# Rescheduling the index-row refresh on the vector engine and the table rounding on the scalar engine around the first block's lookups

A Trainium2 kernel in raw Bass, reviewed for correctness before it was run.

## The reference

~~~python
import numpy as np
import jax
import jax.numpy as jnp
def _softmax(x, axis=-1):
    return jax.nn.softmax(x, axis=axis)
def _gelu(x):
    return jax.nn.gelu(x, approximate=True)
def _silu(x):
    return jax.nn.silu(x)
def _sigmoid(x):
    return jax.nn.sigmoid(x)
def _layernorm(x, axis=-1, eps=1e-05):
    m = jnp.mean(x, axis=axis, keepdims=True)
    v = jnp.var(x, axis=axis, keepdims=True)
    return (x - m) / jnp.sqrt(v + eps)
def _scatter_add(tgt, idx, src, axis=0):
    return tgt.at[idx].add(src)
def _segment_sum(src, seg, n):
    return jax.ops.segment_sum(src, seg, n)
kernel_name = 'mk_dlrm_tower_d1_rec_r8_3367c5'
def setup_inputs(seed: int=0):
    np.random.seed(seed)
    _w = jnp.asarray
    def _rec_inputs():
        import jax
        import jax.numpy as jnp
        _tk = jax.random.key(seed)
        dense_ctx = jax.random.normal(jax.random.fold_in(_tk, 190), (2048, 16), jnp.float32)
        ids = jnp.stack([jax.random.randint(jax.random.fold_in(_tk, 200 + f), (2048,), 0, v, jnp.int32) for f, v in enumerate([1250, 12500, 12500, 1000, 1000, 1000, 125000, 1000, 1250, 12500, 12500, 1250, 12500, 1000, 1250, 1250, 1250, 12500, 12500, 1000, 1000, 1000, 1250, 12500, 1250, 1250, 1250, 1250, 1250, 1000, 1250, 1250])], axis=1)
        tbl_0 = 0.05 * jax.random.normal(jax.random.fold_in(_tk, 500 + 0), (1250, 128), jnp.float32)
        tbl_1 = 0.05 * jax.random.normal(jax.random.fold_in(_tk, 500 + 1), (12500, 128), jnp.float32)
        tbl_2 = 0.05 * jax.random.normal(jax.random.fold_in(_tk, 500 + 2), (12500, 128), jnp.float32)
        tbl_3 = 0.05 * jax.random.normal(jax.random.fold_in(_tk, 500 + 3), (1000, 128), jnp.float32)
        tbl_4 = 0.05 * jax.random.normal(jax.random.fold_in(_tk, 500 + 4), (1000, 128), jnp.float32)
        tbl_5 = 0.05 * jax.random.normal(jax.random.fold_in(_tk, 500 + 5), (1000, 128), jnp.float32)
        tbl_6 = 0.05 * jax.random.normal(jax.random.fold_in(_tk, 500 + 6), (125000, 128), jnp.float32)
        tbl_7 = 0.05 * jax.random.normal(jax.random.fold_in(_tk, 500 + 7), (1000, 128), jnp.float32)
        tbl_8 = 0.05 * jax.random.normal(jax.random.fold_in(_tk, 500 + 8), (1250, 128), jnp.float32)
        tbl_9 = 0.05 * jax.random.normal(jax.random.fold_in(_tk, 500 + 9), (12500, 128), jnp.float32)
        tbl_10 = 0.05 * jax.random.normal(jax.random.fold_in(_tk, 500 + 10), (12500, 128), jnp.float32)
        tbl_11 = 0.05 * jax.random.normal(jax.random.fold_in(_tk, 500 + 11), (1250, 128), jnp.float32)
        tbl_12 = 0.05 * jax.random.normal(jax.random.fold_in(_tk, 500 + 12), (12500, 128), jnp.float32)
        tbl_13 = 0.05 * jax.random.normal(jax.random.fold_in(_tk, 500 + 13), (1000, 128), jnp.float32)
        tbl_14 = 0.05 * jax.random.normal(jax.random.fold_in(_tk, 500 + 14), (1250, 128), jnp.float32)
        tbl_15 = 0.05 * jax.random.normal(jax.random.fold_in(_tk, 500 + 15), (1250, 128), jnp.float32)
        tbl_16 = 0.05 * jax.random.normal(jax.random.fold_in(_tk, 500 + 16), (1250, 128), jnp.float32)
        tbl_17 = 0.05 * jax.random.normal(jax.random.fold_in(_tk, 500 + 17), (12500, 128), jnp.float32)
        tbl_18 = 0.05 * jax.random.normal(jax.random.fold_in(_tk, 500 + 18), (12500, 128), jnp.float32)
        tbl_19 = 0.05 * jax.random.normal(jax.random.fold_in(_tk, 500 + 19), (1000, 128), jnp.float32)
        tbl_20 = 0.05 * jax.random.normal(jax.random.fold_in(_tk, 500 + 20), (1000, 128), jnp.float32)
        tbl_21 = 0.05 * jax.random.normal(jax.random.fold_in(_tk, 500 + 21), (1000, 128), jnp.float32)
        tbl_22 = 0.05 * jax.random.normal(jax.random.fold_in(_tk, 500 + 22), (1250, 128), jnp.float32)
        tbl_23 = 0.05 * jax.random.normal(jax.random.fold_in(_tk, 500 + 23), (12500, 128), jnp.float32)
        tbl_24 = 0.05 * jax.random.normal(jax.random.fold_in(_tk, 500 + 24), (1250, 128), jnp.float32)
        tbl_25 = 0.05 * jax.random.normal(jax.random.fold_in(_tk, 500 + 25), (1250, 128), jnp.float32)
        tbl_26 = 0.05 * jax.random.normal(jax.random.fold_in(_tk, 500 + 26), (1250, 128), jnp.float32)
        tbl_27 = 0.05 * jax.random.normal(jax.random.fold_in(_tk, 500 + 27), (1250, 128), jnp.float32)
        tbl_28 = 0.05 * jax.random.normal(jax.random.fold_in(_tk, 500 + 28), (1250, 128), jnp.float32)
        tbl_29 = 0.05 * jax.random.normal(jax.random.fold_in(_tk, 500 + 29), (1000, 128), jnp.float32)
        tbl_30 = 0.05 * jax.random.normal(jax.random.fold_in(_tk, 500 + 30), (1250, 128), jnp.float32)
        tbl_31 = 0.05 * jax.random.normal(jax.random.fold_in(_tk, 500 + 31), (1250, 128), jnp.float32)
        _rk = jax.random.fold_in(_tk, 7)
        W_top1 = 0.0441942 * jax.random.normal(jax.random.fold_in(_tk, 801), (512, 512), jnp.float32)
        W_top2 = 0.0441942 * jax.random.normal(jax.random.fold_in(_tk, 802), (512, 256), jnp.float32)
        W_top3 = 0.0625 * jax.random.normal(jax.random.fold_in(_tk, 803), (256, 1), jnp.float32)
        b_top1 = jnp.zeros((512,), jnp.float32)
        b_top2 = jnp.zeros((256,), jnp.float32)
        return (dense_ctx, ids, tbl_0, tbl_1, tbl_2, tbl_3, tbl_4, tbl_5, tbl_6, tbl_7, tbl_8, tbl_9, tbl_10, tbl_11, tbl_12, tbl_13, tbl_14, tbl_15, tbl_16, tbl_17, tbl_18, tbl_19, tbl_20, tbl_21, tbl_22, tbl_23, tbl_24, tbl_25, tbl_26, tbl_27, tbl_28, tbl_29, tbl_30, tbl_31, W_top1, b_top1, W_top2, b_top2, W_top3)
    dense_ctx, ids, tbl_0, tbl_1, tbl_2, tbl_3, tbl_4, tbl_5, tbl_6, tbl_7, tbl_8, tbl_9, tbl_10, tbl_11, tbl_12, tbl_13, tbl_14, tbl_15, tbl_16, tbl_17, tbl_18, tbl_19, tbl_20, tbl_21, tbl_22, tbl_23, tbl_24, tbl_25, tbl_26, tbl_27, tbl_28, tbl_29, tbl_30, tbl_31, W_top1, b_top1, W_top2, b_top2, W_top3 = _rec_inputs()
    def _L0_rec_setup():
        import jax, jax.numpy as jnp
        import numpy as np
        N_FEATS = 32
        EMBED_D = 128
        BATCH = 2048
        SELF_INTERACTION = False
        key = jax.random.key(seed)
        x = jax.random.normal(key, (BATCH, N_FEATS, EMBED_D), dtype=jnp.float32)
        return {'x': x}
    _L0_rec_all = _L0_rec_setup()
    _L0_rec_in = {k: v for k, v in _L0_rec_all.items() if k in ()}
    del _L0_rec_all
    return {'dense_ctx': dense_ctx, 'ids': ids, 'tbl_0': tbl_0, 'tbl_1': tbl_1, 'tbl_2': tbl_2, 'tbl_3': tbl_3, 'tbl_4': tbl_4, 'tbl_5': tbl_5, 'tbl_6': tbl_6, 'tbl_7': tbl_7, 'tbl_8': tbl_8, 'tbl_9': tbl_9, 'tbl_10': tbl_10, 'tbl_11': tbl_11, 'tbl_12': tbl_12, 'tbl_13': tbl_13, 'tbl_14': tbl_14, 'tbl_15': tbl_15, 'tbl_16': tbl_16, 'tbl_17': tbl_17, 'tbl_18': tbl_18, 'tbl_19': tbl_19, 'tbl_20': tbl_20, 'tbl_21': tbl_21, 'tbl_22': tbl_22, 'tbl_23': tbl_23, 'tbl_24': tbl_24, 'tbl_25': tbl_25, 'tbl_26': tbl_26, 'tbl_27': tbl_27, 'tbl_28': tbl_28, 'tbl_29': tbl_29, 'tbl_30': tbl_30, 'tbl_31': tbl_31, 'W_top1': W_top1, 'b_top1': b_top1, 'W_top2': W_top2, 'b_top2': b_top2, 'W_top3': W_top3}
def reference(dense_ctx, ids, tbl_0, tbl_1, tbl_2, tbl_3, tbl_4, tbl_5, tbl_6, tbl_7, tbl_8, tbl_9, tbl_10, tbl_11, tbl_12, tbl_13, tbl_14, tbl_15, tbl_16, tbl_17, tbl_18, tbl_19, tbl_20, tbl_21, tbl_22, tbl_23, tbl_24, tbl_25, tbl_26, tbl_27, tbl_28, tbl_29, tbl_30, tbl_31, W_top1, b_top1, W_top2, b_top2, W_top3):
    import jax
    import jax.numpy as jnp
    def _L0_rec_ref(x):
        import jax, jax.numpy as jnp
        import numpy as np
        N_FEATS = 32
        EMBED_D = 128
        BATCH = 2048
        SELF_INTERACTION = False
        B, N, D = x.shape
        dot = jnp.einsum('bnd,bmd->bnm', x, x)
        k = 0 if SELF_INTERACTION else 1
        iu, ju = jnp.triu_indices(N, k=k)
        flat = dot[:, iu, ju]
        return flat
    e = jnp.stack([tbl_0[ids[:, 0]], tbl_1[ids[:, 1]], tbl_2[ids[:, 2]], tbl_3[ids[:, 3]], tbl_4[ids[:, 4]], tbl_5[ids[:, 5]], tbl_6[ids[:, 6]], tbl_7[ids[:, 7]], tbl_8[ids[:, 8]], tbl_9[ids[:, 9]], tbl_10[ids[:, 10]], tbl_11[ids[:, 11]], tbl_12[ids[:, 12]], tbl_13[ids[:, 13]], tbl_14[ids[:, 14]], tbl_15[ids[:, 15]], tbl_16[ids[:, 16]], tbl_17[ids[:, 17]], tbl_18[ids[:, 18]], tbl_19[ids[:, 19]], tbl_20[ids[:, 20]], tbl_21[ids[:, 21]], tbl_22[ids[:, 22]], tbl_23[ids[:, 23]], tbl_24[ids[:, 24]], tbl_25[ids[:, 25]], tbl_26[ids[:, 26]], tbl_27[ids[:, 27]], tbl_28[ids[:, 28]], tbl_29[ids[:, 29]], tbl_30[ids[:, 30]], tbl_31[ids[:, 31]]], axis=1)
    z = _L0_rec_ref(e)
    z = z.reshape(z.shape[0], -1)
    h = jnp.concatenate([z, dense_ctx], axis=1)
    h = jnp.maximum(h @ W_top1 + b_top1, 0.0)
    h = jnp.maximum(h @ W_top2 + b_top2, 0.0)
    y = h @ W_top3
    return y
_drawn_inputs = setup_inputs
def setup_inputs(seed=0):
    import zlib
    import numpy as np
    out = dict(_drawn_inputs(seed))
    spreads = {'b_top1': (0.0, 0.1), 'b_top2': (0.0, 0.1)}
    factors = {}
    for name, (base, spread) in spreads.items():
        noise = np.random.default_rng([zlib.crc32(name.encode()), seed]).standard_normal(out[name].shape)
        drawn = base * np.exp(spread * noise) if base else spread * noise
        out[name] = jnp.asarray(drawn.astype(out[name].dtype))
    for name, factor in factors.items():
        out[name] = (out[name] * factor).astype(out[name].dtype)
    return out
~~~

## The kernel before

This version passed the check below.

~~~python
from contextlib import ExitStack
import concourse.bass as bass
from concourse import mybir
F32 = mybir.dt.float32
F16 = mybir.dt.float16
F32R = mybir.dt.float32r
I32 = mybir.dt.int32
ALU = mybir.AluOpType
ACT = mybir.ActivationFunctionType
P = 128
BATCH = 2048
FEATS = 32
DENSE = 16
TILES = BATCH // P
BLOCK_TILES = 2
BLOCKS = TILES // BLOCK_TILES
BS = BLOCK_TILES * P
LAST = BLOCKS - 1
FIRST_TILE = slice(0, P)
SECOND_TILE = slice(P, BS)
GROUP = 4
LOOKED = (3, 4, 5, 7, 13, 19, 20, 21, 29, 0)
CHUNKS = (8,) * 9 + (10,)
RP = 125
MAX_CHUNKS = max(CHUNKS)
GATHERED = tuple(f for f in range(FEATS) if f not in LOOKED)
ORDER = GATHERED + LOOKED
NG = len(GATHERED)
NL = len(LOOKED)
RING = 3
RAW = 3
FIRST_TURNS = 4
GROUPS = -(-NG // GROUP)
CHUNK_AT = [sum(CHUNKS[:j]) for j in range(NL + 1)]
SLOT_CHUNKS = [max(CHUNKS[j::RING]) for j in range(RING)]
SLOT_AT = [sum(SLOT_CHUNKS[:j]) for j in range(RING + 1)]
ALIKE = [(j, j + CHUNKS.count(CHUNKS[j])) for j in range(NL) if j == 0 or CHUNKS[j] != CHUNKS[j - 1]]
LOOKED_BANKS = -(-NL // 2)
QUADS = 4
QT = P // QUADS
PLANES = 6
WHOLE = ((0, 32, 26, 6, 0),
         (1, 32, 20, 6, 0),
         (2, 32, 0, 6, 0),
         (3, 32, 6, 2, 0))
ON_TOP = ((0, 1, 1, 1, 5),
          (1, 8, 2, 6, 0),
          (2, 20, 14, 6, 0),
          (3, 14, 8, 6, 0))
DENSE_AT = (3, 16, 2)
H1 = 512
H2 = 256
C1 = H1 // P
C2 = H2 // P
SECOND_TURNS = C1 - (GROUPS - FIRST_TURNS)
assert SECOND_TURNS + 4 == GROUPS
DMA = 16
def group(g):
    return range(g * GROUP, min((g + 1) * GROUP, NG))
def turns_after_lookup(j):
    return [j // 2] if j % 2 == 1 and j // 2 < FIRST_TURNS else []
def turns_after_chunk(c):
    return ((0, FIRST_TURNS + c),) if FIRST_TURNS + c < GROUPS else ((1, FIRST_TURNS + c - GROUPS),)
def build(nc, ids, lookup_ids, lookup_counts, row_counts, first_rows, tables, dense, eye, w1, b1, w2, b2, w3, out):
    with ExitStack() as ctx:
        def sb(name, shape, dt=F32):
            return ctx.enter_context(nc.sbuf_tensor(name, shape, dt))
        def pb(name, shape):
            return ctx.enter_context(nc.psum_tensor(name, shape, F32))
        def sem(name):
            return ctx.enter_context(nc.semaphore(name))
        ids_sb = sb("ids_sb", [P, TILES, FEATS], I32)
        counts_sb = sb("counts_sb", [P, 2, FEATS])
        rows_all = sb("rows_all", [P, TILES, FEATS], I32)
        rows = [sb(f"rows{h}", [P, FEATS], I32) for h in range(2)]
        gathered = sb("gathered", [P, 2, NG, P])
        lookup_counts_sb = sb("lookup_counts_sb", [BLOCKS * NL, 2])
        lookup_row = sb("lookup_row", [BLOCKS * NL, BS], F16)
        lookup_rows = nc.dram_tensor("lookup_rows", (BLOCKS, NL * BS), F16).ap()
        row_sb = sb("row_sb", [P, NL, BS], F16)
        first_rows_sb = sb("first_rows_sb", [P, len(ALIKE)])
        onehot = sb("onehot", [P, SLOT_AT[RING], BS], F32R)
        high = sb("high", [P, CHUNK_AT[NL] * P], F32R)
        low = sb("low", [P, CHUNK_AT[NL] * P], F32R)
        embT = sb("embT", [P, BS, FEATS])
        pairs = sb("pairs", [P, PLANES, BS])
        lookup_sb = pairs[0:BLOCKS * NL, 0, :].bitcast(I32)
        lookup_wrapped = pairs[0:BLOCKS * NL, 1, :]
        wrapped = pairs[:, 2:4, :].rearrange("p r b -> p (r b)").rearrange("p (t f) -> p t f", f=FEATS)
        eye_sb = sb("eye_sb", [P, P])
        w1_place = sb("w1_place", [P, RAW * MAX_CHUNKS * P])
        w1_sb = w1_place[:, 0:PLANES * H1].rearrange("p (r n) -> p r n", r=PLANES)
        raw = w1_place[0:RP].rearrange("p (s n) -> p s n", s=RAW)
        w2_sb = sb("w2_sb", [P, C1, H2])
        w3_sb = sb("w3_sb", [P, C2])
        b1_sb = sb("b1_sb", [P, C1])
        b2_sb = sb("b2_sb", [P, C2])
        h1T = sb("h1T", [P, C1, BS])
        h2T = sb("h2T", [P, C2, BS])
        y_sb = sb("y_sb", [P, TILES])
        dots = pb("dots", [P, QT, FEATS])
        trans = [pb(f"trans{k}", [P, GROUP, P]) for k in range(2)]
        hidden = [pb(f"hidden{k}", [P, H1]) for k in range(2)]
        looked = [pb(f"looked{k}", [P, 2, BS]) for k in range(2)]
        y_ps = hidden[0][:, BS:BS + BLOCK_TILES]
        ids_loaded = sem("ids_loaded")
        lookup_ids_loaded = sem("lookup_ids_loaded")
        index_step = sem("index_step")
        rows_ready = sem("rows_ready")
        lookup_step = sem("lookup_step")
        lookup_stored = sem("lookup_stored")
        row_loaded = sem("row_loaded")
        rows_shifted = sem("rows_shifted")
        first_rows_loaded = sem("first_rows_loaded")
        raw_loaded = [sem(f"raw_loaded{k}") for k in range(RAW)]
        high_done = sem("high_done")
        low_done = sem("low_done")
        onehot_ready = sem("onehot_ready")
        lookups = sem("lookups")
        looked_free = sem("looked_free")
        admitted = sem("admitted")
        eye_loaded = sem("eye_loaded")
        dense_in = sem("dense_in")
        weights_loaded = sem("weights_loaded")
        got = [[sem(f"got{h}_{q}") for q in range(GROUPS)] for h in range(2)]
        turned = sem("turned")
        trans_free = sem("trans_free")
        dotted = sem("dotted")
        whole_dve = sem("whole_dve")
        whole_act = sem("whole_act")
        pairs_dve = sem("pairs_dve")
        pairs_act = sem("pairs_act")
        layer_out = sem("layer_out")
        relu_done = sem("relu_done")
        y_out = sem("y_out")
        y_moved = sem("y_moved")
        stored = sem("stored")
        def move_dots(copy, h, quads, parts):
            for s in quads:
                for c, n, m, cols, r in parts:
                    inst = copy(
                        pairs[32 * c:32 * c + n, r:r + cols, h * P + s * QT:h * P + (s + 1) * QT].rearrange(
                            "p r t -> p t r"),
                        dots[32 * s:32 * s + n, :, m:m + cols])
            return inst
        block = ctx.enter_context(nc.Block())
        @block.sync
        def _(sp):
            sp.dma_start(ids_sb[:], ids.rearrange("(p t) f -> p t f", t=TILES)).then_inc(ids_loaded, DMA)
            sp.dma_start(lookup_sb, lookup_ids).then_inc(lookup_ids_loaded, DMA)
            for j, f in enumerate(LOOKED):
                if j >= RAW:
                    sp.wait_ge(low_done, j - RAW + 1)
                src = tables[f].rearrange("(p c) d -> p (c d)", c=CHUNKS[j])
                for p0, p1 in ((0, RP // 16 * 16), (RP // 16 * 16, RP)):
                    sp.dma_start(raw[p0:p1, j % RAW, 0:CHUNKS[j] * P], src[p0:p1, :]).then_inc(raw_loaded[j % RAW], DMA)
            sp.wait_ge(low_done, NL)
            for dst, src in ((w1_sb, w1), (w2_sb[:], w2), (w3_sb[:], w3), (b1_sb[:], b1), (b2_sb[:], b2)):
                sp.dma_start(dst, src).then_inc(weights_loaded, DMA)
            def load_dense(k):
                sp.wait_ge(dotted, 2 * k + 1)
                c, n, r = DENSE_AT
                sp.dma_start(pairs[32 * c + n:32 * c + n + DENSE, r:r + 1, :], dense[bass.ds(k, 1), :, :].rearrange(
                    "o f b -> f o b")).then_inc(dense_in, DMA)
            with sp.Fori(0, LAST) as k:
                sp.wait_ge(onehot_ready, NL * (k + 1))
                sp.dma_start(row_sb[:], lookup_rows[bass.ds(k + 1, 1), :].broadcast_to([P, NL * BS]).rearrange(
                    "p (j b) -> p j b", j=NL)).then_inc(row_loaded, DMA)
                load_dense(k)
            load_dense(LAST)
            sp.wait_ge(y_moved, BLOCKS + 1)
            sp.dma_start(out.rearrange("(p t) o -> p (t o)", t=TILES), y_sb[:]).then_inc(stored, DMA)
            sp.wait_ge(stored, DMA)
        @block.gpsimd
        def _(pool):
            def one_block(k, first):
                for h in range(BLOCK_TILES):
                    pool.wait_ge(rows_ready, 2 * k + (h + 1))
                    pool.sem_inc(admitted)
                    for q in range(GROUPS):
                        if not first:
                            pool.wait_ge(turned, 2 * GROUPS * (k - 1) + (GROUPS * h + q + 1))
                            pool.sem_inc(admitted)
                        for g in group(q):
                            f = GATHERED[g]
                            nc.gpsimd.indirect_dma_start(
                                out=gathered[:, h, g, :], out_offset=None, in_=tables[f],
                                in_offset=bass.IndirectOffsetOnAxis(ap=rows[h][:, f:f + 1], axis=0),
                            ).then_inc(got[h][q], DMA)
            one_block(0, True)
            with pool.Fori(1, BLOCKS) as k:
                one_block(k, False)
        @block.vector
        def _(dve):
            dve.sem_inc(y_moved)
            step = 0
            def tile_rows(step, t0, t1):
                nrows, last = (counts_sb[:, n:n + 1, :].broadcast_to([P, t1 - t0, FEATS]) for n in range(2))
                nc.vector.scalar_tensor_tensor(wrapped[:, t0:t1], ids_sb[:, t0:t1], 0.0, nrows, ALU.is_lt,
                                               ALU.mult).then_inc(index_step, 1)
                dve.wait_ge(index_step, step + 1)
                nc.vector.tensor_tensor(wrapped[:, t0:t1], wrapped[:, t0:t1], ids_sb[:, t0:t1],
                                        ALU.add).then_inc(index_step, 1)
                dve.wait_ge(index_step, step + 2)
                nc.vector.scalar_tensor_tensor(rows_all[:, t0:t1], wrapped[:, t0:t1], 0.0, last, ALU.max,
                                               ALU.min).then_inc(index_step, 1)
                dve.wait_ge(index_step, step + 3)
            dve.wait_ge(ids_loaded, 2 * DMA)
            tile_rows(0, 0, 2)
            for h in range(2):
                nc.vector.tensor_copy(rows[h][:], rows_all[:, h, :]).then_inc(rows_ready, 1)
            dve.wait_ge(lookup_ids_loaded, 2 * DMA)
            nc.vector.tensor_scalar(lookup_wrapped, lookup_sb, 0.0, lookup_counts_sb[:, 0:1], ALU.is_lt,
                                    ALU.mult).then_inc(lookup_step, 1)
            dve.wait_ge(lookup_step, 1)
            nc.vector.tensor_tensor(lookup_wrapped, lookup_wrapped, lookup_sb, ALU.add).then_inc(lookup_step, 1)
            dve.wait_ge(lookup_step, 2)
            nc.vector.tensor_scalar(lookup_row[:], lookup_wrapped, 0.0, lookup_counts_sb[:, 1:2], ALU.max,
                                    ALU.min).then_inc(lookup_step, 1)
            tile_rows(3, 2, TILES)
            dve.wait_ge(lookup_step, 3)
            nc.vector.memset(pairs[96:P, 2:PLANES, :], 0.0).then_inc(pairs_dve, 1)
            def split_low(j):
                dve.wait_ge(high_done, j + 1)
                part = slice(CHUNK_AT[j] * P, CHUNK_AT[j + 1] * P)
                nc.vector.tensor_tensor(low[0:RP, part], raw[:, j % RAW, 0:CHUNKS[j] * P],
                                        high[0:RP, part].bitcast(F32), ALU.subtract).then_inc(low_done, 1)
            def make_onehot(j):
                for c in range(CHUNKS[j]):
                    inst = nc.vector.tensor_scalar(onehot[0:RP, SLOT_AT[j % RING] + c, :], row_sb[0:RP, j, :],
                                                   float(c), None, ALU.is_equal)
                inst.then_inc(onehot_ready, 1)
            def next_rows(k, h):
                dve.wait_ge(turned, 2 * GROUPS * k + GROUPS * (h + 1))
                nc.vector.tensor_copy(rows[h][:], rows_all[:, bass.ds(2 * k + (2 + h), 1), :].rearrange(
                    "p o f -> p (o f)")).then_inc(rows_ready, 1)
            def other_onehots(k):
                for j in range(RING, NL):
                    dve.wait_ge(lookups, NL * k + (j - RING + 1))
                    make_onehot(j)
            def first_onehots(k, after_lookups=True):
                dve.wait_ge(row_loaded, DMA * (k + 1))
                for n, (j0, j1) in enumerate(ALIKE):
                    inst = nc.vector.tensor_scalar(row_sb[:, j0:j1, :], row_sb[:, j0:j1, :],
                                                   first_rows_sb[:, n:n + 1], None, ALU.subtract)
                inst.then_inc(rows_shifted, 1)
                dve.wait_ge(rows_shifted, k + 1)
                if after_lookups:
                    dve.wait_ge(lookups, NL * k)
                for j in range(RING):
                    make_onehot(j)
            def move_dots_of(k, h):
                dve.wait_ge(dotted, 2 * k + (h + 1))
                move_dots(nc.vector.tensor_copy, h, (0, 1), WHOLE).then_inc(whole_dve, 1)
                dve.wait_ge(whole_dve, 2 * k + (h + 1))
                move_dots(nc.vector.tensor_copy, h, (0, 1), ON_TOP).then_inc(pairs_dve, 1)
            def move_results(k):
                dve.wait_ge(y_out, k + 1)
                nc.vector.tensor_copy(y_sb[:, bass.ds(2 * k, 2)], y_ps).then_inc(y_moved, 1)
            for j in range(RING):
                split_low(j)
            dve.wait_ge(first_rows_loaded, DMA)
            first_onehots(0, False)
            for j in range(RING, NL):
                split_low(j)
                dve.wait_ge(lookups, j - RING + 1)
                make_onehot(j)
            next_rows(0, 0)
            first_onehots(1)
            move_dots_of(0, 0)
            next_rows(0, 1)
            move_dots_of(0, 1)
            with dve.Fori(1, LAST) as k:
                other_onehots(k)
                next_rows(k, 0)
                first_onehots(k + 1)
                move_dots_of(k, 0)
                next_rows(k, 1)
                move_results(k - 1)
                move_dots_of(k, 1)
            other_onehots(LAST)
            move_dots_of(LAST, 0)
            move_results(LAST - 1)
            move_dots_of(LAST, 1)
            move_results(LAST)
        @block.scalar
        def _(act):
            act.dma_start(counts_sb[:], row_counts).then_inc(ids_loaded, DMA)
            act.dma_start(lookup_counts_sb[:], lookup_counts).then_inc(lookup_ids_loaded, DMA)
            act.dma_start(first_rows_sb[:], first_rows).then_inc(first_rows_loaded, DMA)
            act.dma_start(eye_sb[:], eye).then_inc(eye_loaded, DMA)
            act.sem_inc(pairs_act)
            act.sem_inc(trans_free, 2)
            act.sem_inc(looked_free, 2)
            for j in range(NL):
                if j == 1:
                    act.wait_ge(lookup_step, 3)
                    act.dma_start(lookup_rows.rearrange("k (j b) -> (k j) b", j=NL),
                                  lookup_row[:]).then_inc(lookup_stored, DMA)
                act.wait_ge(raw_loaded[j % RAW], 2 * DMA * (j // RAW + 1))
                nc.scalar.copy(high[0:RP, CHUNK_AT[j] * P:CHUNK_AT[j + 1] * P],
                               raw[:, j % RAW, 0:CHUNKS[j] * P]).then_inc(high_done, 1)
                if j == 2:
                    act.wait_ge(lookup_stored, DMA)
                    act.dma_start(row_sb[:], lookup_rows[0:1, :].broadcast_to([P, NL * BS]).rearrange(
                        "p (j b) -> p j b", j=NL)).then_inc(row_loaded, DMA)
            def move_turned(k, h, g):
                act.wait_ge(turned, 2 * GROUPS * k + (GROUPS * h + g + 1))
                places = group(g)
                nc.scalar.copy(
                    embT[:, h * P:(h + 1) * P, places[0]:places[-1] + 1].rearrange("p b f -> p f b"),
                    trans[g % 2][:, 0:len(places), :]).then_inc(trans_free, 1)
            def lookups_and_turns(k):
                for j in range(NL):
                    if j % 2 == 1 or j == NL - 1:
                        first = j // 2 * 2
                        act.wait_ge(lookups, NL * k + (j + 1))
                        nc.scalar.copy(embT[:, :, NG + first:NG + j + 1].rearrange("p b f -> p f b"),
                                       looked[j // 2 % 2][:, 0:j + 1 - first, :]).then_inc(looked_free, 1)
                    for g in turns_after_lookup(j):
                        move_turned(k, 0, g)
            def relu(rnd, u, cols=slice(0, BS)):
                c, (dst, bias) = (u, (h1T, b1_sb)) if u < C1 else (u - C1, (h2T, b2_sb))
                act.wait_ge(layer_out, (C1 + C2) * rnd + (u + 1))
                nc.scalar.activation(dst[:, c, cols], hidden[u % 2][:, cols], ACT.Relu,
                                     bias=bias[:, c:c + 1]).then_inc(relu_done, 1)
            def move_dots_of(k, h):
                act.wait_ge(dotted, 2 * k + (h + 1))
                move_dots(nc.scalar.copy, h, (2, 3), WHOLE).then_inc(whole_act, 1)
                act.wait_ge(whole_act, 2 * k + (h + 1))
                move_dots(nc.scalar.copy, h, (2, 3), ON_TOP).then_inc(pairs_act, 1)
            def layers_and_turns(k):
                for c in range(C1):
                    relu(k - 1, c)
                    for h, g in turns_after_chunk(c):
                        move_turned(k, h, g)
                move_dots_of(k, 0)
                move_turned(k, 1, SECOND_TURNS)
                relu(k - 1, C1)
                move_turned(k, 1, SECOND_TURNS + 1)
                relu(k - 1, C1 + 1)
                move_turned(k, 1, SECOND_TURNS + 2)
            lookups_and_turns(0)
            for g in range(FIRST_TURNS, GROUPS):
                move_turned(0, 0, g)
            move_dots_of(0, 0)
            for g in range(GROUPS):
                move_turned(0, 1, g)
            move_dots_of(0, 1)
            act.wait_ge(weights_loaded, 5 * DMA)
            with act.Fori(1, LAST) as k:
                lookups_and_turns(k)
                layers_and_turns(k)
                move_turned(k, 1, GROUPS - 1)
                move_dots_of(k, 1)
            lookups_and_turns(LAST)
            layers_and_turns(LAST)
            for c in range(C1):
                relu(LAST, c, FIRST_TILE)
                if c == C1 - 2:
                    move_turned(LAST, 1, GROUPS - 1)
            move_dots_of(LAST, 1)
            for c in range(C2):
                relu(LAST, C1 + c, FIRST_TILE)
            for u in range(C1 + C2):
                relu(BLOCKS, u, SECOND_TILE)
        @block.tensor
        def _(pe):
            pe.wait_ge(eye_loaded, DMA)
            def look_up(k, j):
                bank, half = j // 2 % 2, j % 2
                if half == 0:
                    pe.wait_ge(looked_free, LOOKED_BANKS * k + (j // 2 + 1 + (LOOKED_BANKS % 2 if j == 0 else 0)))
                pe.wait_ge(onehot_ready, NL * k + (j + 1))
                for c in range(CHUNKS[j]):
                    at = (CHUNK_AT[j] + c) * P
                    for part in (high, low):
                        inst = nc.tensor.matmul(looked[bank][:, half, :], part[0:RP, at:at + P],
                                                onehot[0:RP, SLOT_AT[j % RING] + c, :],
                                                start=(c == 0 and part is high),
                                                stop=(c == CHUNKS[j] - 1 and part is low))
                inst.then_inc(lookups, 1)
            def turn(k, h, g):
                pe.wait_ge(got[h][g], len(group(g)) * DMA * (k + 1))
                pe.wait_ge(trans_free, 2 * GROUPS * k + (GROUPS * h + g + 1))
                for j, place in enumerate(group(g)):
                    inst = nc.tensor.transpose(trans[g % 2][:, j, :], gathered[:, h, place, :], eye_sb[:])
                inst.then_inc(turned, 1)
            def dot(k, h):
                pe.wait_ge(looked_free, LOOKED_BANKS * k + (LOOKED_BANKS + 2))
                pe.wait_ge(trans_free, 2 * GROUPS * k + (GROUPS * (h + 1) + 2))
                pe.wait_ge(pairs_dve, 2 * k + (h + 1))
                pe.wait_ge(pairs_act, 2 * k + (h + 1))
                for t in range(QT):
                    for s in range(QUADS):
                        e = embT[:, h * P + s * QT + t, :]
                        inst = nc.tensor.matmul(dots[32 * s:32 * s + 32, t, :], e, e, start=True, stop=True)
                inst.then_inc(dotted, 1)
            def layer1(rnd, c, cols=slice(0, BS)):
                if c >= 2:
                    pe.wait_ge(relu_done, (C1 + C2) * rnd + (c - 1))
                for r in range(PLANES):
                    inst = nc.tensor.matmul(hidden[c % 2][:, cols], w1_sb[:, r, c * P:(c + 1) * P],
                                            pairs[:, r, cols], start=(r == 0), stop=(r == PLANES - 1))
                inst.then_inc(layer_out, 1)
            def layer2(rnd, c, cols=slice(0, BS)):
                pe.wait_ge(relu_done, (C1 + C2) * rnd + C1)
                for r in range(C1):
                    inst = nc.tensor.matmul(hidden[c % 2][:, cols], w2_sb[:, r, c * P:(c + 1) * P],
                                            h1T[:, r, cols], start=(r == 0), stop=(r == C1 - 1))
                inst.then_inc(layer_out, 1)
            def layer3(rnd):
                pe.wait_ge(relu_done, (C1 + C2) * (rnd + 1))
                for h in range(BLOCK_TILES):
                    for r in range(C2):
                        inst = nc.tensor.matmul(y_ps[:, h:h + 1], h2T[:, r, h * P:(h + 1) * P], w3_sb[:, r:r + 1],
                                                start=(r == 0), stop=(r == C2 - 1))
                inst.then_inc(y_out, 1)
            def wait_pairs(tiles, blocks):
                pe.wait_ge(pairs_dve, tiles + 1)
                pe.wait_ge(pairs_act, tiles + 1)
                pe.wait_ge(dense_in, DMA * blocks)
            for j in range(NL):
                pe.wait_ge(low_done, j + 1)
                look_up(0, j)
                for g in turns_after_lookup(j):
                    turn(0, 0, g)
            for g in range(FIRST_TURNS, GROUPS):
                turn(0, 0, g)
            dot(0, 0)
            for g in range(GROUPS):
                turn(0, 1, g)
            dot(0, 1)
            look_up(1, 0)
            pe.wait_ge(weights_loaded, 5 * DMA)
            def block_before(k):
                for j in range(1, NL):
                    look_up(k, j)
                    for g in turns_after_lookup(j):
                        turn(k, 0, g)
                wait_pairs(2 * k, k)
                pe.wait_ge(y_moved, k)
                for c in range(C1):
                    layer1(k - 1, c)
                    for h, g in turns_after_chunk(c):
                        turn(k, h, g)
                dot(k, 0)
                turn(k, 1, SECOND_TURNS)
                layer2(k - 1, 0)
                turn(k, 1, SECOND_TURNS + 1)
                layer2(k - 1, 1)
                turn(k, 1, SECOND_TURNS + 2)
            with pe.Fori(1, LAST) as k:
                block_before(k)
                turn(k, 1, GROUPS - 1)
                look_up(k + 1, 0)
                layer3(k - 1)
                dot(k, 1)
            block_before(LAST)
            layer3(LAST - 1)
            wait_pairs(TILES - 1, BLOCKS)
            pe.wait_ge(y_moved, BLOCKS)
            for c in range(C1):
                layer1(LAST, c, FIRST_TILE)
                if c == C1 - 2:
                    turn(LAST, 1, GROUPS - 1)
            dot(LAST, 1)
            for c in range(C2):
                layer2(LAST, c, FIRST_TILE)
            wait_pairs(TILES, BLOCKS)
            pe.wait_ge(relu_done, (C1 + C2) * BLOCKS)
            for c in range(C1):
                layer1(BLOCKS, c, SECOND_TILE)
            for c in range(C2):
                layer2(BLOCKS, c, SECOND_TILE)
            layer3(BLOCKS)
def pair_rows():
    import numpy as np
    lies = {}
    for c, n, m, cols, r in WHOLE + ON_TOP:
        for row in range(n):
            for col in range(cols):
                lies[32 * c + row, r + col] = (row, m + col)
    where = {f: n for n, f in enumerate(ORDER)}
    first = {}
    for at, pair in lies.items():
        first.setdefault(frozenset(pair), at)
    place = np.full((P, PLANES), -1)
    at = 0
    for a in range(FEATS):
        for b in range(a + 1, FEATS):
            place[first[frozenset((where[a], where[b]))]] = at
            at += 1
    c, n, r = DENSE_AT
    place[32 * c + n:32 * c + n + DENSE, r] = at + np.arange(DENSE)
    return place
def kernel(**inputs):
    import concourse.bacc as bacc
    import numpy as np
    from concourse.bass_utils import run_bass_kernel_spmd
    tables = [np.ascontiguousarray(inputs[f"tbl_{f}"]) for f in range(FEATS)]
    w_top1 = np.asarray(inputs["W_top1"])
    counts = np.array([t.shape[0] for t in tables], np.float32)
    arrays = {
        "ids": np.ascontiguousarray(inputs["ids"]),
        "lookup_ids": np.ascontiguousarray(
            np.asarray(inputs["ids"])[:, LOOKED].reshape(P, BLOCKS, BLOCK_TILES, NL).transpose(1, 3, 2, 0)
        ).reshape(BLOCKS * NL, BS),
        "lookup_counts": np.tile(np.stack([counts, counts - 1], 1)[list(LOOKED)], (BLOCKS, 1)),
        "first_rows": np.arange(P, dtype=np.float32)[:, None] * np.array([CHUNKS[j] for j, _ in ALIKE], np.float32),
        "row_counts": np.ascontiguousarray(np.broadcast_to(np.stack([counts, counts - 1]), (P, 2, FEATS))),
        "dense": np.ascontiguousarray(
            np.asarray(inputs["dense_ctx"]).reshape(P, BLOCKS, BLOCK_TILES, DENSE).transpose(1, 3, 2, 0)
        ).reshape(BLOCKS, DENSE, BS),
        "eye": np.eye(P, dtype=np.float32),
        "w1": np.ascontiguousarray(np.pad(w_top1, ((0, 1), (0, 0)))[pair_rows()]),
        "b1": np.ascontiguousarray(np.asarray(inputs["b_top1"]).reshape(C1, P).T),
        "w2": np.ascontiguousarray(np.asarray(inputs["W_top2"]).reshape(C1, P, H2).transpose(1, 0, 2)),
        "b2": np.ascontiguousarray(np.asarray(inputs["b_top2"]).reshape(C2, P).T),
        "w3": np.ascontiguousarray(np.asarray(inputs["W_top3"]).reshape(C2, P).T),
    }
    for f, table in enumerate(tables):
        arrays[f"tbl_{f}"] = table
    nc = bacc.Bacc("TRN2", target_bir_lowering=False, num_devices=1)
    ap = {n: nc.dram_tensor(n, a.shape, mybir.dt.from_np(a.dtype), kind="ExternalInput").ap()
          for n, a in arrays.items()}
    out = nc.dram_tensor("y", (BATCH, 1), F32, kind="ExternalOutput").ap()
    build(nc, ap["ids"], ap["lookup_ids"], ap["lookup_counts"], ap["row_counts"], ap["first_rows"],
          [ap[f"tbl_{f}"] for f in range(FEATS)], ap["dense"], ap["eye"],
          ap["w1"], ap["b1"], ap["w2"], ap["b2"], ap["w3"], out)
    return run_bass_kernel_spmd(nc, [arrays], core_ids=[0]).results[0]["y"]
~~~

## The change

The row indices for the next block are refreshed as soon as the gathers that read them have landed, instead of after all their transposes. The second tile's refresh moves behind that tile's dot moves. On the scalar engine only the first four lookup tables are rounded up front; the other six are rounded one per lookup step of the first block, four tables ahead, so lookup results and turned groups leave PSUM earlier during start-up.

~~~diff
--- before.py
+++ after.py
@@ -230,9 +230,10 @@
                     inst = nc.vector.tensor_scalar(onehot[0:RP, SLOT_AT[j % RING] + c, :], row_sb[0:RP, j, :],
                                                    float(c), None, ALU.is_equal)
                 inst.then_inc(onehot_ready, 1)
             def next_rows(k, h):
-                dve.wait_ge(turned, 2 * GROUPS * k + GROUPS * (h + 1))
+                for q in range(GROUPS):
+                    dve.wait_ge(got[h][q], len(group(q)) * DMA * (k + 1))
                 nc.vector.tensor_copy(rows[h][:], rows_all[:, bass.ds(2 * k + (2 + h), 1), :].rearrange(
                     "p o f -> p (o f)")).then_inc(rows_ready, 1)
             def other_onehots(k):
                 for j in range(RING, NL):
@@ -267,18 +268,18 @@
                 make_onehot(j)
             next_rows(0, 0)
             first_onehots(1)
             move_dots_of(0, 0)
+            move_dots_of(0, 1)
             next_rows(0, 1)
-            move_dots_of(0, 1)
             with dve.Fori(1, LAST) as k:
                 other_onehots(k)
                 next_rows(k, 0)
                 first_onehots(k + 1)
                 move_dots_of(k, 0)
-                next_rows(k, 1)
                 move_results(k - 1)
                 move_dots_of(k, 1)
+                next_rows(k, 1)
             other_onehots(LAST)
             move_dots_of(LAST, 0)
             move_results(LAST - 1)
             move_dots_of(LAST, 1)
@@ -291,28 +292,31 @@
             act.dma_start(eye_sb[:], eye).then_inc(eye_loaded, DMA)
             act.sem_inc(pairs_act)
             act.sem_inc(trans_free, 2)
             act.sem_inc(looked_free, 2)
-            for j in range(NL):
-                if j == 1:
-                    act.wait_ge(lookup_step, 3)
-                    act.dma_start(lookup_rows.rearrange("k (j b) -> (k j) b", j=NL),
-                                  lookup_row[:]).then_inc(lookup_stored, DMA)
+            def round_high(j):
                 act.wait_ge(raw_loaded[j % RAW], 2 * DMA * (j // RAW + 1))
                 nc.scalar.copy(high[0:RP, CHUNK_AT[j] * P:CHUNK_AT[j + 1] * P],
                                raw[:, j % RAW, 0:CHUNKS[j] * P]).then_inc(high_done, 1)
-                if j == 2:
-                    act.wait_ge(lookup_stored, DMA)
-                    act.dma_start(row_sb[:], lookup_rows[0:1, :].broadcast_to([P, NL * BS]).rearrange(
-                        "p (j b) -> p j b", j=NL)).then_inc(row_loaded, DMA)
+            round_high(0)
+            act.wait_ge(lookup_step, 3)
+            act.dma_start(lookup_rows.rearrange("k (j b) -> (k j) b", j=NL), lookup_row[:]).then_inc(lookup_stored, DMA)
+            round_high(1)
+            round_high(2)
+            act.wait_ge(lookup_stored, DMA)
+            act.dma_start(row_sb[:], lookup_rows[0:1, :].broadcast_to([P, NL * BS]).rearrange(
+                "p (j b) -> p j b", j=NL)).then_inc(row_loaded, DMA)
+            round_high(3)
             def move_turned(k, h, g):
                 act.wait_ge(turned, 2 * GROUPS * k + (GROUPS * h + g + 1))
                 places = group(g)
                 nc.scalar.copy(
                     embT[:, h * P:(h + 1) * P, places[0]:places[-1] + 1].rearrange("p b f -> p f b"),
                     trans[g % 2][:, 0:len(places), :]).then_inc(trans_free, 1)
-            def lookups_and_turns(k):
+            def lookups_and_turns(k, first=False):
                 for j in range(NL):
+                    if first and j + RING + 1 < NL:
+                        round_high(j + RING + 1)
                     if j % 2 == 1 or j == NL - 1:
                         first = j // 2 * 2
                         act.wait_ge(lookups, NL * k + (j + 1))
                         nc.scalar.copy(embT[:, :, NG + first:NG + j + 1].rearrange("p b f -> p f b"),
@@ -339,9 +343,9 @@
                 relu(k - 1, C1)
                 move_turned(k, 1, SECOND_TURNS + 1)
                 relu(k - 1, C1 + 1)
                 move_turned(k, 1, SECOND_TURNS + 2)
-            lookups_and_turns(0)
+            lookups_and_turns(0, True)
             for g in range(FIRST_TURNS, GROUPS):
                 move_turned(0, 0, g)
             move_dots_of(0, 0)
             for g in range(GROUPS):
~~~

## The check

The check is the build for the chip, then a run in the instruction-level simulator with its race detector on. The run must end, and the outputs must be finite and agree with the reference within bounds. The ways it can end:

A. it passes
B. a data race: two accesses to the same memory (SBUF, PSUM or DRAM) that nothing orders, a PSUM bank conflict among them
C. a semaphore race: a wait that different increments can meet, or an increment or clear that is not ordered with a wait and can change what the wait sees
D. deadlock or hang: instructions wait on each other for ever, whether the build finds the cycle, the simulator stops, or the run times out
E. NaN or inf turns up in an output or on the way
F. wrong values: finite, but they differ from the reference by more than the check allows
G. a read of memory that was never written or still holds another tile's data, or an access out of bounds
H. the build refuses the kernel: no space, an operand or instruction that the hardware rules do not allow, or a check of the builder such as low-precision accumulation
I. the chip stops the program with an error

## The review, before the run

**Rounding interleaved with lookups (most risk).** `lookups_and_turns(k, first=False)` tests `if first and j + RING + 1 < NL:`, and the same body assigns `first = j // 2 * 2` whenever `j % 2 == 1 or j == NL - 1`. The flag is overwritten during the Python unroll.

For `lookups_and_turns(0, True)`:
- j=0 emits `round_high(4)`.
- j=1 emits `round_high(5)`, then sets first=0.
- j=2 and j=3 see 0, so `round_high(6)` and `round_high(7)` are never emitted. j=3 then sets first=2.
- j=4 and j=5 see 2 and emit `round_high(8)` and `round_high(9)`.
- From j=6 on, the bound 10 < 10 fails.

Block 0 therefore raises `high_done` to 4+2+2 = 8, not 10. Parts 6 and 7 of `high` have no writer.

For k ≥ 1 the default False becomes 0, then 2. `round_high(8)` and `round_high(9)` are then emitted in the loop body and for LAST, reading `raw` after `w1_sb` has replaced it in `w1_place`.

**First consequence in time.** `round_high(8)` needs `raw_loaded[2]` ≥ 96, so load 8. SP issues load 8 at `low_done` ≥ 6, which `split_low(5)` supplies. The wait passes and `high_done` becomes 7.

That value releases DVE's `split_low(6)`, which reads slot 0 of `raw` and part 6 of `high`.
- Load 6 wrote slot 0 and raised `raw_loaded[0]` to 96. The only ACT waits on that semaphore so far were 32 and 64. No wait on load 6's own count stands before this DVE read.
- The Trainium skill's "DMA: Bandwidth & Descriptors" says completion is not FIFO per issuing engine.
- Part 6 of `high` was never written, so the same instruction takes NaN as its second operand and puts NaN in `low`.

Load 9 also overwrites slot 0 after `low_done` ≥ 7.

**If the run went on.** `round_high(9)` lifts `high_done` to 8 and `split_low(7)` runs. `split_low(8)` then waits for 9. ACT at j=9 waits for `lookups` ≥ 10, PE waits for `low_done` ≥ 9, and SP waits for `low_done` ≥ 10 before the weights. No engine can move, so this is a deadlock in block 0.

**Index rows, `next_rows`.** The gathers of block k, tile h are the only readers of `rows[h]`. The new waits cover every `got[h][q]` at `len(group(q)) * DMA * (k + 1)`: 64 for the five full groups and 32 for the last, per block. These are the counts `turn` uses. Block k+1's gathers cannot start before `rows_ready`, so they cannot meet the wait early. Safe.

**Moved `next_rows(k, 1)`.** `rows_ready` still goes 2, 2k+3, 2k+4, in the order that pool waits. `dot(k, 1)` needs only block k's gathers, so DVE waiting for `dotted` first closes no cycle. Safe.

**Gather buffer.** `gathered` is still protected by pool's own `turned` wait before each group. An earlier `rows_ready` does not weaken it.

**Start-up order on ACT.** `round_high(0..3)`, the `lookup_step` wait, the store and the `row_sb` load keep their order. Loads 3, 4 and 5 need `low_done` 1, 2 and 3, which DVE reaches before `first_onehots(0, False)`. `round_high(4)` and `round_high(5)` are emitted before the copy at j=1, so no cycle arises there.

**PSUM.** The `looked_free` and `trans_free` counts are unchanged, and the copies keep their waits. Shapes, dtypes and layouts are also unchanged.

**Least trust:** the reuse of `first` in `lookups_and_turns`. The version cannot pass. What remains open is which symptom is reported first. `split_low(6)` runs before the engines stall, and, if nothing else orders it, its unordered read of `raw` against load 6's DMA write is exposed there. The unwritten `high` operand is met at the same instruction, and the hang only later.

Chances: A 1%, B 42%, C 2%, D 24%, E 11%, F 2%, G 16%, H 1%, I 1%.

Forecast: B

## The result

The version read memory that it had not written, or went out of bounds.

~~~text
RuntimeError: Attempt to read data for sbuf tensor high (id: 17) accessed memory that's uninitialized
~~~

## The repair

A later version passed the same check. Against the failing version:

~~~diff
--- before.py
+++ after.py
@@ -236,7 +236,7 @@
                 nc.vector.tensor_copy(rows[h][:], rows_all[:, bass.ds(2 * k + (2 + h), 1), :].rearrange(
                     "p o f -> p (o f)")).then_inc(rows_ready, 1)
             def other_onehots(k):
-                for j in range(RING, NL):
+                for j in range(RING + 1, NL):
                     dve.wait_ge(lookups, NL * k + (j - RING + 1))
                     make_onehot(j)
             def first_onehots(k, after_lookups=True):
@@ -250,6 +250,9 @@
                     dve.wait_ge(lookups, NL * k)
                 for j in range(RING):
                     make_onehot(j)
+            def next_onehot(k):
+                dve.wait_ge(lookups, NL * k + 1)
+                make_onehot(RING)
             def move_dots_of(k, h):
                 dve.wait_ge(dotted, 2 * k + (h + 1))
                 move_dots(nc.vector.tensor_copy, h, (0, 1), WHOLE).then_inc(whole_dve, 1)
@@ -271,12 +274,14 @@
             move_dots_of(0, 0)
             move_dots_of(0, 1)
             next_rows(0, 1)
+            next_onehot(1)
             with dve.Fori(1, LAST) as k:
                 other_onehots(k)
                 next_rows(k, 0)
                 first_onehots(k + 1)
                 move_dots_of(k, 0)
                 move_results(k - 1)
+                next_onehot(k + 1)
                 move_dots_of(k, 1)
                 next_rows(k, 1)
             other_onehots(LAST)
@@ -312,9 +317,9 @@
                 nc.scalar.copy(
                     embT[:, h * P:(h + 1) * P, places[0]:places[-1] + 1].rearrange("p b f -> p f b"),
                     trans[g % 2][:, 0:len(places), :]).then_inc(trans_free, 1)
-            def lookups_and_turns(k, first=False):
+            def lookups_and_turns(k, with_highs=False):
                 for j in range(NL):
-                    if first and j + RING + 1 < NL:
+                    if with_highs and j + RING + 1 < NL:
                         round_high(j + RING + 1)
                     if j % 2 == 1 or j == NL - 1:
                         first = j // 2 * 2
~~~

## Which parts matter

Each of these was run through the same check:

- only the part of the repair at lines 239 to 239 (from `for j in range(RING, NL):`) of the failing version: read memory that it had not written, or went out of bounds, as before
- only the part of the repair at lines 253 to 253 (from `def move_dots_of(k, h):`) of the failing version: read memory that it had not written, or went out of bounds, as before
- only the part of the repair at lines 315 to 317 (from `def lookups_and_turns(k, first=False):`) of the failing version: passed the check

## Why

**The lines.** The failing version gives `lookups_and_turns(k, first=False)` a flag and tests it with `if first and j + RING + 1 < NL:`. The same loop body already has a local of that name: `first = j // 2 * 2`, assigned whenever `j % 2 == 1 or j == NL - 1`. After the first odd `j`, the test reads the start of a lookup pair instead of the flag. All of this happens while Python unrolls the loop.

**What is emitted for block 0.** The call is `lookups_and_turns(0, True)`, with `RING` = 3 and `NL` = 10.

- j=0 emits `round_high(4)`.
- j=1 emits `round_high(5)`, then sets `first` to 0.
- j=2 and j=3 see 0, so `round_high(6)` and `round_high(7)` are missing. j=3 then sets `first` to 2.
- j=4 and j=5 see 2 and emit `round_high(8)` and `round_high(9)`.

With `round_high(0)` to `round_high(3)` emitted earlier, parts 6 and 7 of `high` have no writer anywhere in the program.

**How the read comes about.** `high_done` counts copies and does not say which part was copied.

1. After `round_high(5)` the count is 6, and `split_low(5)` brings `low_done` to 6.
2. SP's wait before load 8, `low_done` ≥ 8 - 3 + 1 = 6, passes.
3. ACT, at j=4, runs `round_high(8)` once `raw_loaded[2]` reaches 2 * 16 * 3 = 96. It writes part 8 and makes `high_done` 7.
4. DVE's `split_low(6)` waits with `dve.wait_ge(high_done, j + 1)`, which is 7. It passes and reads `high[0:RP, part]` for part 6.

That is the message: a read of `high` that is uninitialized. The message names no engine or instruction. By the code, `split_low(6)` is the first reader of an unwritten part. PE's `look_up(0, 6)` comes later, since it is behind `low_done` ≥ 7.

**The repair.** Renaming the flag to `with_highs` in the signature and in the test (lines 315 to 317) passed the check alone. It is a cure. The flag now stays true through block 0, so j=0 to j=5 emit `round_high(4)` to `round_high(9)` in order, and `high_done` = n again means parts 0 to n-1 are written. It stays false in later blocks. There, the failing version also emits `round_high(8)` and `round_high(9)`, which read `raw` after the weights are loaded into the same `w1_place`.

**Unrelated lines.** `range(RING + 1, NL)` alone and the definition of `next_onehot` alone each failed as before. The two calls of `next_onehot` were not run alone. Since the rename alone passes, none of these lines is needed; they reschedule one one-hot build.

**Not settled.** `split_low(6)` also reads slot 0 of `raw` with no wait on `raw_loaded[0]` for load 6, because the missing `round_high(6)` carried that wait. The later stall in block 0, with `split_low(8)` waiting for `high_done` 9 after only 8 copies, was not reached.

## On a chip

Yes, by the code's counts, though not run on a chip. `split_low(6)` would take whatever bytes SBUF holds in part 6 of `high`. Then DVE waits in `split_low(8)` for a ninth `high_done`, while ACT, ahead of its next `round_high` in code order, waits at j=9 for ten lookups that need `low_done` from that same `split_low(8)`, so the kernel would hang.

## The review in hindsight

The review named the cause and the reading instruction, but chose another letter: it forecast B at 42% and gave G 16%.

The deciding step was "its unordered read of `raw` against load 6's DMA write is exposed there". It took the missing wait on `raw_loaded[0]` to leave the read unordered, though load 8's full count, on the same queue and on all 16 engines, covers load 6. Both operands are read in the same `split_low(6)`. The unwritten operand needed no timing argument: the review had already written "Part 6 of `high` was never written". A part with no writer is uninitialized under every schedule, while the race depends on what the detector sees as ordered.

The review also let that operand pass as NaN entering `low`, although a tool may refuse the read itself, as this one did.

Its findings that `next_rows` and its move are safe and that the gather buffer is still protected agree with the run in which only the rename was applied: those lines were still in that version and it passed.

## What to carry to other kernels

When a parameter is added to a helper that unrolls a loop in Python, check that no assignment in the body reuses its name, and list the instructions emitted for every trip. A semaphore that counts completions does not say which slice was written, so a skipped producer can let a later one release the wrong reader. When several symptoms meet at one instruction, an operand that has no writer anywhere is unwritten under any schedule and should weigh more than one that only lacks a wait on its own semaphore, since a wait on a later DMA of the same queue may cover it.
